# SchNet interaction block: filters, gather, scatter-add, output layer, layer norm

A Trainium2 kernel in raw Bass, and a series of changes to it. Each change is traced through the code, then its result is given.

`prepare` computes h = x W_in + b into DRAM, zeroes four `agg` replicas and builds per-group index tables; its engines other than tensor end the block with waits on their own work. `edges` walks quads of 512 edges: tensor computes filters, one-hot gathers and duplicate-merging products, scalar the softplus parts, vector the masks, targets and messages, and gpsimd scatter-adds each of a quad's four tiles into its own replica. `finish` sums the replicas, applies the output layer, softplus, the residual and the normalisation. Engines are ordered by counting semaphores: in `edges` and `finish` most start with a credit of 4, so `after(k)` = k + 5 means quads 0 to k are done, and a wait `after(k - n)` mostly guards a ring of n slots. Most loops run `passes` trips of four quads and then a `rest`, with some stages one or two quads ahead.

## The inputs

The reference program's inputs, by name, type and shape:

~~~text
x: float32 [12500, 128]
src: int32 [400000]
dst: int32 [400000]
edge_attr_20: float32 [400000, 20]
edge_weight: float32 [400000]
L0_gnn_W_in: float32 [128, 128]
L0_gnn_b_in: float32 [128]
L0_gnn_W_f: float32 [128, 20]
L0_gnn_b_f: float32 [128]
L0_gnn_W_out: float32 [128, 128]
L0_gnn_b_out: float32 [128]
~~~

## The kernel

This version passes the check below.

~~~python
from contextlib import ExitStack
import concourse.bass as bass
from concourse import mybir
ALU = mybir.AluOpType
ACT = mybir.ActivationFunctionType
AX_X = mybir.AxisListType.X
F32 = mybir.dt.float32
BF16 = mybir.dt.bfloat16
I32 = mybir.dt.int32
P = 128
QUAD = 4
QE = QUAD * P
GROUP = 2
GT = GROUP * QUAD
GE = GROUP * QE
REPLICAS = QUAD
EPS = 1e-5
C_SRC, C_WEIGHT, C_DUMMY, C_NODE = 0, GT, 2 * GT, 3 * GT
COLS = 3 * GT + 1
CREDIT = 4
HS = 5
def after(k):
    return k + CREDIT + 1
def quad_of(i, j):
    return i * (2 * GROUP) + j
def group_of(i, j):
    return i * 2 + j // GROUP
def prepare(nc, t):
    A_, S = t["dram"], t["sbuf"]
    cols_all, dst_all, ident, tri = S["cols_all"], S["dst_all"], S["ident"], S["tri"]
    nodes_pad, tiles, groups = t["nodes_pad"], t["tiles"], t["groups"]
    blocks = -(-groups // P)
    hi_mask = (-(-t["nodes"] // P) * P - 1)
    hi_mask = (1 << hi_mask.bit_length()) - P
    nq = nodes_pad // QE
    passes = nq // HS
    assert nq % HS == 0 and hi_mask < (1 << 15)
    with ExitStack() as ctx:
        def sb(name, shape, dt):
            return ctx.enter_context(nc.sbuf_tensor(f"{name}_sb", shape, dt))
        def sem(name):
            return ctx.enter_context(nc.semaphore(f"{name}_sem"))
        nat = sb("nat", [P, 2, tiles], I32)
        hi_int = sb("hi_int", [P, tiles], I32)
        hi_row = sb("hi_row", [P, 2, tiles], BF16)
        lo_row = sb("lo_row", [P, 2, tiles], BF16)
        src_col = sb("src_col", [P, tiles], I32)
        w_col = sb("w_col", [P, tiles], F32)
        dst_g = sb("dst_g", [P, blocks, GE], I32)
        least = sb("least", [P, blocks], F32)
        most = sb("most", [P, blocks], F32)
        span = sb("span", [P, blocks], F32)
        wide = sb("wide", [P, blocks], F32)
        wide_any = sb("wide_any", [P, 1], F32)
        base_int = sb("base_int", [P, blocks], I32)
        base_bc = sb("base_bc", [P, groups], I32)
        part_i = sb("part_i", [P, 1], I32)
        part = sb("part", [P, 1], F32)
        dummy = sb("dummy_row", [P, 1], F32)
        ones_col = sb("ones_col", [P, 1], F32)
        ones_sq = sb("ones_sq", [P, P], F32)
        zeros = sb("zeros", [P, nodes_pad // 8], F32)
        xT = sb("xT", [P, HS, QE], F32)
        h_sb = sb("h_sb", [P, HS, QE], F32)
        w_in = sb("w_in", [P, P], F32)
        b_in = sb("b_in", [P, P], F32)
        h_ps = ctx.enter_context(nc.psum_tensor("h_ps", [P, HS, QE], F32))
        flag_ps = ctx.enter_context(nc.psum_tensor("flag_ps", [P, QE], F32))
        dstg_in, nat_in, dnat_in = sem("dstg_in"), sem("nat_in"), sem("dnat_in")
        col_in, w_in_sem, wts_in, tab_in = sem("col_in"), sem("w_in_sem"), sem("wts_in"), sem("tab_in")
        xT_in = [sem(f"xT_in{s}") for s in range(HS)]
        h_out = [sem(f"h_out{s}") for s in range(HS)]
        rows_out, base_out, base_in, basebc_in = (sem("rows_out"), sem("base_out"), sem("base_in"),
                                                  sem("basebc_in"))
        zeroed, zeros_set, part_set, dummy_set = sem("zeroed"), sem("zeros_set"), sem("part_set"), sem("dummy_set")
        consts_set, lims_set, lims_done, span_done = (sem("consts_set"), sem("lims_set"), sem("lims_done"),
                                                      sem("span_done"))
        base_done, flag_mm, flag_done, hi_masked = sem("base_done"), sem("flag_mm"), sem("flag_done"), sem("hi_masked")
        hi_done, lo_done, cols_set, h_mm, h_done = (sem("hi_done"), sem("lo_done"), sem("cols_set"), sem("h_mm"),
                                                    sem("h_done"))
        iota_done, attr_ones, sel_zero, sel_set = (sem("iota_done"), sem("attr_ones"), sem("sel_zero"),
                                                   sem("sel_set"))
        masks_base, masks_done, weights_set = sem("masks_base"), sem("masks_done"), sem("weights_set")
        block = ctx.enter_context(nc.Block())
        @block.sync
        def _(sp):
            for b in range(blocks):
                n = min(P, groups - b * P)
                sp.dma_start(dst_g[0:n, b, :], A_["dst_g"][b * P:b * P + n]).then_inc(dstg_in, 16)
            sp.dma_start(w_in[:], A_["w_inT"]).then_inc(wts_in, 16)
            sp.dma_start(b_in[:], A_["b_in"]).then_inc(wts_in, 16)
            sp.dma_start(nat[:, 0, :], A_["src_nat"]).then_inc(nat_in, 16)
            sp.dma_start(nat[:, 1, :], A_["dst_nat"]).then_inc(dnat_in, 16)
            sp.dma_start(src_col[:], A_["src_col"]).then_inc(col_in, 16)
            sp.dma_start(w_col[:], A_["w_col"]).then_inc(w_in_sem, 16)
            sp.dma_start(dst_all[:], A_["dst_col"]).then_inc(tab_in, 16)
            sp.dma_start(S["w_f"][:], A_["w_fT"]).then_inc(tab_in, 16)
            sp.dma_start(S["w_out"][:], A_["w_outT"]).then_inc(tab_in, 16)
            sp.dma_start(S["b_out"][:], A_["b_out"]).then_inc(tab_in, 16)
            def load_x(i, s, again):
                if again:
                    sp.wait_ge(h_mm, i * HS + (s + 1 - HS))
                sp.dma_start(xT[:, s, :], A_["xT"][:, bass.ds(i * (HS * QE) + s * QE, QE)]).then_inc(xT_in[s], 16)
            for s in range(HS):
                load_x(0, s, False)
            sp.wait_ge(base_done, 1)
            for b in range(blocks):
                n = min(P, groups - b * P)
                sp.dma_start(A_["bases"][b * P:b * P + n], base_int[0:n, b:b + 1]).then_inc(base_out, 16)
            with sp.Fori(1, passes) as i:
                for s in range(HS):
                    load_x(i, s, True)
            sp.wait_ge(base_out, 16 * blocks)
            bases_row = A_["bases"].rearrange("g a -> a g")
            sp.dma_start(S["base_row"][:], bases_row[:, 0:groups]).then_inc(base_in, 16)
            sp.dma_start(base_bc[:], bases_row[:, 0:groups].broadcast_to([P, groups])).then_inc(basebc_in, 16)
            sp.wait_ge(hi_done, 2)
            sp.wait_ge(lo_done, 2)
            for a in range(2):
                for r, half in ((2 * a, hi_row), (2 * a + 1, lo_row)):
                    sp.dma_start(A_["rows"][r].rearrange("(p c) -> p c", p=P), half[:, a, :]).then_inc(rows_out, 16)
            sp.wait_ge(rows_out, 64)
            sp.wait_ge(base_in, 16)
            sp.wait_ge(tab_in, 64)
        @block.gpsimd
        def _(pool):
            nc.gpsimd.memset(zeros[:], 0.0).then_inc(zeros_set, 1)
            nc.gpsimd.iota(part_i[:], pattern=[[0, 1]], base=0, channel_multiplier=1).then_inc(iota_done, 1)
            nc.gpsimd.memset(ones_sq[:], 1.0).then_inc(masks_base, 1)
            pool.wait_ge(zeros_set, 1)
            step = nodes_pad // 8
            for q in range(8):
                for r in range(REPLICAS):
                    flat = A_["agg"][r].rearrange("(p a) f -> p (a f)", p=P)
                    n = nodes_pad // 8
                    pool.dma_start(flat[:, q * n:(q + 1) * n], zeros[:]).then_inc(zeroed, 16)
            pool.wait_ge(masks_base, 1)
            nc.gpsimd.affine_select(out=tri[:], in_=ones_sq[:], compare_op=ALU.is_ge, fill=0.0, base=0,
                                    pattern=[[-1, P]], channel_multiplier=1).then_inc(masks_done, 1)
            nc.gpsimd.affine_select(out=ident[:], in_=ones_sq[:], compare_op=ALU.is_equal, fill=0.0, base=0,
                                    pattern=[[-1, P]], channel_multiplier=1).then_inc(masks_done, 1)
            pool.wait_ge(w_in_sem, 16)
            nc.gpsimd.tensor_copy(cols_all[:, :, C_WEIGHT:C_WEIGHT + GT],
                                  w_col[:].rearrange("p (g t) -> p g t", t=GT)).then_inc(weights_set, 1)
            pool.wait_ge(weights_set, 1)
            pool.wait_ge(masks_done, 2)
            pool.wait_ge(zeroed, 16 * 8 * REPLICAS)
        @block.scalar
        def _(act):
            def store_h(i, s):
                act.wait_ge(h_done, i * HS + (s + 1))
                rows = A_["h"][bass.ds(i * (HS * QE) + s * QE, QE)].rearrange("(p t) f -> p (t f)", t=QUAD)
                act.dma_start(rows, h_sb[:, s, :]).then_inc(h_out[s], 16)
            with act.Fori(0, passes) as i:
                for s in range(HS):
                    store_h(i, s)
            for a in range(2):
                act.wait_ge(hi_masked, a + 1)
                nc.scalar.copy(hi_row[:, a, :], hi_int[:]).then_inc(hi_done, 1)
            for s in range(HS):
                act.wait_ge(h_out[s], 16 * passes)
        @block.tensor
        def _(pe):
            pe.wait_ge(wts_in, 32)
            def products(i, s, again):
                pe.wait_ge(xT_in[s], i * 16 + 16)
                if again:
                    pe.wait_ge(h_done, i * HS + (s + 1 - HS))
                x_s = xT[:, s, :].rearrange("k (p t) -> k p t", t=QUAD)
                for q in range(QUAD):
                    mm = nc.tensor.matmul(h_ps[:, s, q * P:(q + 1) * P], x_s[:, :, q], w_in[:], start=True, stop=True)
                mm.then_inc(h_mm, 1)
            for s in range(HS):
                products(0, s, False)
            with pe.Fori(1, passes) as i:
                for s in range(HS):
                    products(i, s, True)
            pe.wait_ge(span_done, 3)
            nc.tensor.matmul(flag_ps[0:1, 0:1], wide_any[:], ones_col[:], start=True, stop=True).then_inc(flag_mm, 1)
        @block.vector
        def _(dve):
            nc.vector.memset(least[:], 0.0).then_inc(lims_set, 1)
            nc.vector.memset(most[:], 0.0).then_inc(lims_set, 1)
            nc.vector.memset(ones_col[:], 1.0)
            nc.vector.memset(S["ones_row"][:], 1.0)
            nc.vector.memset(S["half"][:], 0.5)
            nc.vector.memset(S["minus_half"][:], -0.5)
            nc.vector.memset(S["attr"][:], 1.0)
            nc.vector.memset(S["sel_src"][:], 0.0).then_inc(sel_zero, 1)
            nc.vector.memset(S["sel_dst"][:], 1.0).then_inc(sel_zero, 1)
            dve.wait_ge(sel_zero, 2)
            nc.vector.memset(S["sel_src"][0:2, :], 1.0)
            nc.vector.memset(S["sel_dst"][0:2, :], 0.0).then_inc(sel_set, 1)
            dve.wait_ge(dstg_in, 16 * blocks)
            dve.wait_ge(lims_set, 2)
            for b in range(blocks):
                n = min(P, groups - b * P)
                nc.vector.tensor_reduce(least[0:n, b:b + 1], dst_g[0:n, b, :], AX_X, ALU.min).then_inc(lims_done, 1)
                nc.vector.tensor_reduce(most[0:n, b:b + 1], dst_g[0:n, b, :], AX_X, ALU.max).then_inc(lims_done, 1)
            dve.wait_ge(lims_done, 2 * blocks)
            nc.vector.tensor_copy(base_int[:], least[:]).then_inc(base_done, 1)
            nc.vector.tensor_tensor(span[:], most[:], least[:], ALU.subtract).then_inc(span_done, 1)
            dve.wait_ge(span_done, 1)
            nc.vector.tensor_scalar(wide[:], span[:], float(P - 1), None, ALU.is_gt).then_inc(span_done, 1)
            dve.wait_ge(span_done, 2)
            nc.vector.tensor_reduce(wide_any[:], wide[:], AX_X, ALU.add).then_inc(span_done, 1)
            def split(a, arrived):
                dve.wait_ge(arrived, 16)
                if a:
                    dve.wait_ge(hi_done, a)
                nc.vector.tensor_scalar(hi_int[:], nat[:, a, :], hi_mask, None, ALU.bitwise_and).then_inc(hi_masked, 1)
                dve.wait_ge(hi_masked, a + 1)
                nc.vector.tensor_tensor(lo_row[:, a, :], nat[:, a, :], hi_int[:], ALU.subtract).then_inc(lo_done, 1)
            def add_bias(i, s, again):
                dve.wait_ge(h_mm, i * HS + (s + 1))
                if again:
                    dve.wait_ge(h_out[s], i * 16)
                nc.vector.tensor_tensor(h_sb[:, s, :].rearrange("p (t f) -> p t f", t=QUAD),
                                        h_ps[:, s, :].rearrange("p (t f) -> p t f", t=QUAD),
                                        b_in[:].rearrange("p (a f) -> p a f", a=1).broadcast_to([P, QUAD, P]),
                                        ALU.add).then_inc(h_done, 1)
            dve.wait_ge(wts_in, 32)
            for s in range(HS):
                add_bias(0, s, False)
            with dve.Fori(1, passes) as i:
                for s in range(HS):
                    add_bias(i, s, True)
            split(0, nat_in)
            dve.wait_ge(iota_done, 1)
            nc.vector.tensor_copy(part[:], part_i[:]).then_inc(part_set, 1)
            dve.wait_ge(part_set, 1)
            nc.vector.tensor_scalar(dummy[:], part[:], float(t["nodes"]), None, ALU.add).then_inc(dummy_set, 1)
            dve.wait_ge(col_in, 16)
            nc.vector.tensor_copy(cols_all[:, :, C_SRC:C_SRC + GT],
                                  src_col[:].rearrange("p (g t) -> p g t", t=GT)).then_inc(cols_set, 1)
            dve.wait_ge(dummy_set, 1)
            nc.vector.tensor_scalar(cols_all[:, :, C_DUMMY:C_DUMMY + GT],
                                    src_col[:].rearrange("p (g t) -> p g t", t=GT), -1.0, dummy[:, 0:1],
                                    ALU.mult, ALU.add).then_inc(cols_set, 1)
            split(1, dnat_in)
            dve.wait_ge(flag_mm, 1)
            nc.vector.tensor_copy(S["flag"][:], flag_ps[0:1, 0:1]).then_inc(flag_done, 1)
            dve.wait_ge(basebc_in, 16)
            nc.vector.tensor_scalar(cols_all[:, :, C_NODE], base_bc[:], part[:, 0:1], None,
                                    ALU.add).then_inc(cols_set, 1)
            dve.wait_ge(cols_set, 3)
            dve.wait_ge(flag_done, 1)
            dve.wait_ge(sel_set, 1)
def edges(nc, t):
    A_, S = t["dram"], t["sbuf"]
    cols_all, dst_all, ident, tri = S["cols_all"], S["dst_all"], S["ident"], S["tri"]
    groups = t["groups"]
    quads = groups * GROUP
    passes = (groups - 1) // 2
    rest = quads - 4 * passes
    with ExitStack() as ctx:
        def sb(name, shape, dt):
            return ctx.enter_context(nc.sbuf_tensor(f"{name}_sb", shape, dt))
        def psum(name, shape):
            return ctx.enter_context(nc.psum_tensor(name, shape, F32))
        def sem(name):
            return ctx.enter_context(nc.semaphore(f"{name}_sem"))
        attr = S["attr"]
        KA = attr.shape[0]
        rows = sb("rows", [4, 2, GE], BF16)
        window = sb("window", [P, 2, P], F32)
        cols = sb("cols", [P, 2, COLS], F32)
        dst_i = sb("dst_i", [P, 2, GT], I32)
        onehot = sb("onehot", [P, 2, QE], F32)
        merge = sb("merge", [P, 2, QE], F32)
        count = sb("count", [P, 2, QUAD], F32)
        moved = sb("moved", [P, 2, QUAD], F32)
        target = sb("target", [P, 4, QUAD], I32)
        size = sb("size", [P, 2, QE], F32)
        expo = sb("expo", [P, 2, QE], F32)
        logp = sb("logp", [P, 2, QE], F32)
        filt = sb("filt", [P, QE], F32)
        gath = sb("gath", [P, 2, QE], F32)
        msg = sb("msg", [P, 2, QE], F32)
        stage = sb("stage", [P, 4, QE], F32)
        src_ps = psum("src_ps", [P, QE])
        dst_ps = psum("dst_ps", [P, QE])
        filt_ps = psum("filt_ps", [P, 2, QE])
        gath_ps = psum("gath_ps", [P, 2, QE])
        sum_ps = psum("sum_ps", [P, 2, QE])
        loads_in = [sem(f"loads_in{s}") for s in range(2)]
        gathered = [sem(f"gathered{s}") for s in range(2)]
        scattered = [sem(f"scattered{r}") for r in range(REPLICAS)]
        spread_done = sem("spread_done")
        onehot_done = sem("onehot_done")
        merge_done = sem("merge_done")
        target_done = sem("target_done")
        gather_done = sem("gather_done")
        linear_done = sem("linear_done")
        size_done, exp_done, log_done = sem("size_done"), sem("exp_done"), sem("log_done")
        filt_done = sem("filt_done")
        msg_done = sem("msg_done")
        sum_done = sem("sum_done")
        stage_done = sem("stage_done")
        landed = sem("landed")
        rows_asked = sem("rows_asked")
        moved_done = sem("moved_done")
        cols_done = sem("cols_done")
        block = ctx.enter_context(nc.Block())
        def both_ways(eng, body):
            wide = eng.value_load(S["flag"][0:1, 0:1], min_val=0, max_val=groups)
            with eng.If(wide == 0):
                body(True)
            with eng.Else():
                body(False)
        def steps(eng, step, local, head=()):
            for j in head:
                step(0, j, local)
            with eng.Fori(0, passes) as i:
                for j in range(4):
                    step(i, j, local)
            for j in range(rest):
                step(passes, j, local, last=True)
        def beyond(j, last):
            return last and j >= rest
        @block.sync
        def _(sp):
            def load(i, g, local):
                s = g % 2
                group = i * 2 + g
                sp.wait_ge(linear_done, after((group - 2) * GROUP + 1))
                sp.wait_ge(spread_done, after((group - 2) * GROUP + 1))
                sp.dma_start(attr[0:KA - 1, s, :], A_["attrT"][:, bass.ds(group * GE, GE)]).then_inc(loads_in[s], 16)
                sp.dma_start(rows[:, s, :], A_["rows"][:, bass.ds(group * GE, GE)]).then_inc(loads_in[s], 16)
                if local:
                    sp.wait_ge(gather_done, after((group - 2) * GROUP + 1))
                    base = sp.value_load(S["base_row"][0:1, bass.ds(group, 1)], min_val=0, max_val=t["nodes"] - 1)
                    sp.dma_start(window[:, s, :], A_["h"][bass.ds(base, P)]).then_inc(loads_in[s], 16)
            def body(local):
                with sp.Fori(0, passes) as i:
                    for g in range(2):
                        load(i, g, local)
                for g in range(rest // GROUP):
                    load(passes, g, local)
            both_ways(sp, body)
        def loads(local):
            return 48 if local else 32
        @block.tensor
        def _(pe):
            for s in (spread_done, gather_done, linear_done, sum_done):
                pe.sem_inc(s, CREDIT)
            def arrived(i, j, local):
                pe.wait_ge(loads_in[(j // GROUP) % 2], (i + (j // GROUP) // 2 + 1) * loads(local))
            def spread(i, j, local):
                k, g, e = quad_of(i, j), (j // GROUP) % 2, (j % GROUP) * QE
                arrived(i, j, local)
                pe.wait_ge(merge_done, after(k - 1))
                nc.tensor.matmul(src_ps[:], S["sel_src"][:], rows[:, g, e:e + QE], start=True, stop=True)
                if local:
                    pe.wait_ge(onehot_done, after(k - 1))
                mm = nc.tensor.matmul(dst_ps[:], S["sel_dst"][:], rows[:, g, e:e + QE], start=True, stop=True)
                mm.then_inc(spread_done, 1)
            def linear(i, j, local):
                k, g, e = quad_of(i, j), (j // GROUP) % 2, (j % GROUP) * QE
                arrived(i, j, local)
                pe.wait_ge(filt_done, after(k - 2))
                for q in range(QUAD):
                    mm = nc.tensor.matmul(filt_ps[:, j % 2, q * P:(q + 1) * P], attr[:, g, e + q * P:e + (q + 1) * P],
                                          S["w_f"][:], start=True, stop=True)
                mm.then_inc(linear_done, 1)
            def gather(i, j, local):
                k, g = quad_of(i, j), (j // GROUP) % 2
                pe.wait_ge(onehot_done, after(k))
                pe.wait_ge(msg_done, after(k - 2))
                for q in range(QUAD):
                    mm = nc.tensor.matmul(gath_ps[:, j % 2, q * P:(q + 1) * P], onehot[:, j % 2, q * P:(q + 1) * P],
                                          window[:, g, :], start=True, stop=True)
                mm.then_inc(gather_done, 1)
            def merge_sources(i, j):
                k = quad_of(i, j)
                pe.wait_ge(merge_done, after(k))
                pe.wait_ge(msg_done, after(k))
                pe.wait_ge(stage_done, after(k - 2))
                for q in range(QUAD):
                    sl = slice(q * P, (q + 1) * P)
                    mm = nc.tensor.matmul(sum_ps[:, j % 2, sl], merge[:, j % 2, sl], msg[:, j % 2, sl],
                                          start=True, stop=True)
                mm.then_inc(sum_done, 1)
            def step(i, j, local, last=False):
                if local and not beyond(j + 1, last):
                    gather(i, j + 1, local)
                if not beyond(j + 2, last):
                    spread(i, j + 2, local)
                    linear(i, j + 2, local)
                if j >= 0:
                    merge_sources(i, j)
            def body(local):
                spread(0, 0, local)
                linear(0, 0, local)
                steps(pe, step, local, head=(-1,))
            both_ways(pe, body)
        @block.vector
        def _(dve):
            for s in (onehot_done, merge_done, target_done, filt_done, msg_done, moved_done, cols_done):
                dve.sem_inc(s, CREDIT)
            def begin(i, j, local):
                k, s, g, c = quad_of(i, j), j % 2, (j // GROUP) % 2, (j % GROUP) * QUAD
                group = group_of(i, j)
                if j % GROUP == 0:
                    dve.wait_ge(msg_done, after(k - 3))
                    if not local:
                        nc.vector.tensor_copy(dst_i[:, g, :], dst_all[:, bass.ds(group * GT, GT)])
                    nc.vector.tensor_copy(cols[:, g, :], cols_all[:, bass.ds(group, 1), :].rearrange("p a c -> p (a c)")
                                          ).then_inc(cols_done, 1)
                dve.wait_ge(cols_done, after(group))
                dve.wait_ge(spread_done, after(k))
                if local:
                    dve.wait_ge(gather_done, after(k - 2))
                    nc.vector.tensor_scalar(onehot[:, s, :], dst_ps[:], cols[:, g, C_NODE:C_NODE + 1], None,
                                            ALU.is_equal).then_inc(onehot_done, 1)
                dve.wait_ge(sum_done, after(k - 2))
                for q in range(QUAD):
                    sl = slice(q * P, (q + 1) * P)
                    ins = nc.vector.scalar_tensor_tensor(out=merge[:, s, sl], in0=src_ps[:, sl],
                                                         scalar=cols[:, g, C_SRC + c + q:C_SRC + c + q + 1],
                                                         in1=tri[:], op0=ALU.is_equal, op1=ALU.mult,
                                                         accum_out=count[:, s, q:q + 1])
                ins.then_inc(merge_done, 1)
            def targets_a(i, j):
                k, s, g, c = quad_of(i, j), j % 2, (j // GROUP) % 2, (j % GROUP) * QUAD
                dve.wait_ge(merge_done, after(k))
                nc.vector.scalar_tensor_tensor(out=moved[:, s, :], in0=count[:, s, :], scalar=1.5,
                                               in1=cols[:, g, C_DUMMY + c:C_DUMMY + c + QUAD],
                                               op0=ALU.is_gt, op1=ALU.mult).then_inc(moved_done, 1)
            def targets_b(i, j):
                k, s, g, c = quad_of(i, j), j % 2, (j // GROUP) % 2, (j % GROUP) * QUAD
                dve.wait_ge(moved_done, after(k))
                dve.wait_ge(landed, after(k - 4) * QUAD)
                nc.vector.tensor_tensor(target[:, j % 4, :], moved[:, s, :], cols[:, g, C_SRC + c:C_SRC + c + QUAD],
                                        ALU.add).then_inc(target_done, 1)
            def softplus(i, j):
                k, s = quad_of(i, j), j % 2
                dve.wait_ge(log_done, after(k))
                dve.wait_ge(msg_done, after(k - 1))
                nc.vector.scalar_tensor_tensor(out=filt[:], in0=filt_ps[:, s, :], scalar=0.0, in1=logp[:, s, :],
                                               op0=ALU.max, op1=ALU.add).then_inc(filt_done, 1)
            def messages(i, j, local):
                k, s, g, c = quad_of(i, j), j % 2, (j // GROUP) % 2, (j % GROUP) * QUAD
                dve.wait_ge(filt_done, after(k))
                if local:
                    dve.wait_ge(gather_done, after(k))
                else:
                    dve.wait_ge(gathered[s], (i * 2 + j // 2 + 1) * (16 * QUAD))
                dve.wait_ge(sum_done, after(k - 2))
                rows_of_h = gath_ps if local else gath
                for q in range(QUAD):
                    sl = slice(q * P, (q + 1) * P)
                    ins = nc.vector.scalar_tensor_tensor(out=msg[:, s, sl], in0=filt[:, sl],
                                                         scalar=cols[:, g, C_WEIGHT + c + q:C_WEIGHT + c + q + 1],
                                                         in1=rows_of_h[:, s, sl], op0=ALU.mult, op1=ALU.mult)
                ins.then_inc(msg_done, 1)
            def step(i, j, local, last=False):
                more = not beyond(j + 1, last)
                if more:
                    begin(i, j + 1, local)
                if j >= 0:
                    softplus(i, j)
                if more:
                    targets_a(i, j + 1)
                if j >= 0:
                    messages(i, j, local)
                if more:
                    targets_b(i, j + 1)
            both_ways(dve, lambda local: steps(dve, step, local, head=(-1,)))
        @block.scalar
        def _(act):
            for s in (size_done, exp_done, log_done, stage_done):
                act.sem_inc(s, CREDIT)
            def chain(i, j):
                k, s = quad_of(i, j), j % 2
                act.wait_ge(linear_done, after(k))
                act.wait_ge(exp_done, after(k - 2))
                nc.scalar.activation(size[:, s, :], filt_ps[:, s, :], ACT.Abs).then_inc(size_done, 1)
                act.wait_ge(size_done, after(k))
                act.wait_ge(log_done, after(k - 2))
                nc.scalar.activation(expo[:, s, :], size[:, s, :], ACT.Exp, scale=-1.0).then_inc(exp_done, 1)
                act.wait_ge(exp_done, after(k))
                act.wait_ge(filt_done, after(k - 2))
                nc.scalar.activation(logp[:, s, :], expo[:, s, :], ACT.Ln, bias=S["half"][:, 0:1],
                                     scale=0.5).then_inc(log_done, 1)
            def stage_sums(i, j):
                k = quad_of(i, j)
                act.wait_ge(sum_done, after(k))
                act.wait_ge(landed, after(k - 4) * QUAD)
                nc.scalar.copy(stage[:, j % 4, :], sum_ps[:, j % 2, :]).then_inc(stage_done, 1)
            def step(i, j, local, last=False):
                if not beyond(j + 1, last):
                    chain(i, j + 1)
                if j >= 0:
                    stage_sums(i, j)
            nc.scalar.preload_act_table_set("natural_log_exp_and_others")
            both_ways(act, lambda local: steps(act, step, local, head=(-1,)))
        @block.gpsimd
        def _(pool):
            pool.sem_inc(landed, CREDIT * QUAD)
            def gather_rows(i, j):
                k, s, g, c = quad_of(i, j), j % 2, (j // GROUP) % 2, (j % GROUP) * QUAD
                pool.wait_ge(cols_done, after(group_of(i, j)))
                pool.wait_ge(msg_done, after(k - 2))
                pool.sem_inc(rows_asked, 1)
                for q in range(QUAD):
                    nc.gpsimd.indirect_dma_start(
                        gath[:, s, q * P:(q + 1) * P], None, A_["h"],
                        bass.IndirectOffsetOnAxis(ap=dst_i[:, g, c + q:c + q + 1], axis=0)).then_inc(gathered[s], 16)
            def add(i, j, first):
                k = quad_of(i, j)
                pool.wait_ge(target_done, after(k))
                pool.wait_ge(stage_done, after(k))
                for q in range(QUAD):
                    if not first:
                        pool.wait_ge(scattered[q], k * 16)
                        pool.sem_inc(landed, 1)
                    nc.gpsimd.indirect_dma_start(
                        A_["agg"][q], bass.IndirectOffsetOnAxis(ap=target[:, j % 4, q:q + 1], axis=0),
                        stage[:, j % 4, q * P:(q + 1) * P], None, compute_op=ALU.add).then_inc(scattered[q], 16)
            def step(i, j, local, last=False, first=False):
                if not local and not beyond(j + 1, last):
                    gather_rows(i, j + 1)
                add(i, j, first)
            def body(local):
                if not local:
                    gather_rows(0, 0)
                for j in range(4):
                    step(0, j, local, first=(j == 0))
                with pool.Fori(1, passes) as i:
                    for j in range(4):
                        step(i, j, local)
                for j in range(rest):
                    step(passes, j, local, last=True)
                for q in range(REPLICAS):
                    pool.wait_ge(scattered[q], 16 * quads)
            both_ways(pool, body)
def finish(nc, t):
    A_, S = t["dram"], t["sbuf"]
    ident = S["ident"]
    nodes = t["nodes"]
    nq = -(-nodes // QE)
    passes = (nq - 2) // 4
    rest = nq - 4 * passes
    tail = nodes - (nq - 1) * QE
    assert tail % QUAD == 0
    NIN = REPLICAS + 1
    with ExitStack() as ctx:
        def sb(name, shape, dt=F32):
            return ctx.enter_context(nc.sbuf_tensor(f"{name}_sb", shape, dt))
        def psum(name, shape):
            return ctx.enter_context(nc.psum_tensor(name, shape, F32))
        def sem(name):
            return ctx.enter_context(nc.semaphore(f"{name}_sem"))
        part_sum = sb("part_sum", [P, 4, REPLICAS, QE])
        x_in = sb("x_in", [P, 4, QE])
        pair_a = sb("pair_a", [P, 2, QE])
        pair_b = sb("pair_b", [P, 2, QE])
        aggT = sb("aggT", [P, 2, QE])
        size = sb("n_size", [P, 2, QE])
        expo = sb("n_expo", [P, 2, QE])
        logp = sb("n_logp", [P, 2, QE])
        soft = sb("soft", [P, QE])
        res = sb("res", [P, QE])
        stats = sb("stats", [P, QUAD, 6])
        moments = sb("moments", [P, 2, QUAD, 2])
        rstd = sb("rstd", [P, 2, QUAD])
        varep = sb("varep", [P, 2, QUAD])
        normed = sb("normed", [P, 4, QE])
        aggT_ps = psum("aggT_ps", [P, 2, QE])
        out_ps = psum("out_ps", [P, 2, QE])
        parts_in = [sem(f"parts_in{s}") for s in range(4)]
        stored = [sem(f"stored{s}") for s in range(4)]
        pair_a_done, pair_b_done = sem("pair_a_done"), sem("pair_b_done")
        turned, turned_sb, linear_done = sem("turned"), sem("turned_sb"), sem("n_linear_done")
        size_done, exp_done, log_done = sem("n_size_done"), sem("n_exp_done"), sem("n_log_done")
        soft_done, res_done, stats_done, moments_done = (sem("soft_done"), sem("res_done"), sem("stats_done"),
                                                         sem("moments_done"))
        varep_done, rstd_done, norm_done = sem("varep_done"), sem("rstd_done"), sem("norm_done")
        block = ctx.enter_context(nc.Block())
        def steps(eng, step, head=()):
            for j in head:
                step(0, j)
            with eng.Fori(0, passes) as i:
                for j in range(4):
                    step(i, j)
            for j in range(rest):
                step(passes, j, last=True)
        def beyond(j, last):
            return last and j >= rest
        @block.sync
        def _(sp):
            def step(i, j, last=False):
                k, s = quad_of(i, j), j % 4
                n = tail // QUAD if last and j == rest - 1 else P
                at = bass.ds(k * QE, n * QUAD)
                sp.wait_ge(pair_a_done, after(k - 4))
                sp.wait_ge(pair_b_done, after(k - 4))
                for r in range(REPLICAS):
                    sp.dma_start(part_sum[:, s, r, :], A_["agg"][r][bass.ds(k * QE, QE)].rearrange(
                        "(p t) f -> p (t f)", t=QUAD)).then_inc(parts_in[s], 16)
                sp.wait_ge(res_done, after(k - 4))
                sp.dma_start(x_in[0:n, s, :], A_["x"][at].rearrange("(p t) f -> p (t f)", t=QUAD)
                             ).then_inc(parts_in[s], 16)
            steps(sp, step)
        @block.gpsimd
        def _(pool):
            for s in (pair_b_done, rstd_done):
                pool.sem_inc(s, CREDIT)
            def add_pair(i, j):
                k, s = quad_of(i, j), j % 4
                pool.wait_ge(parts_in[s], (i + j // 4 + 1) * (16 * NIN))
                pool.wait_ge(turned, after(k - 2))
                nc.gpsimd.tensor_tensor(pair_b[:, j % 2, :], part_sum[:, s, 2, :], part_sum[:, s, 3, :],
                                        ALU.add).then_inc(pair_b_done, 1)
            def step(i, j, last=False):
                if not beyond(j + 2, last):
                    add_pair(i, j + 2)
                k = quad_of(i, j)
                pool.wait_ge(varep_done, after(k))
                nc.gpsimd.tensor_tensor(rstd[:, j % 2, :], varep[:, j % 2, :], S["minus_half"][:],
                                        ALU.pow).then_inc(rstd_done, 1)
            add_pair(0, 0)
            add_pair(0, 1)
            steps(pool, step)
        @block.tensor
        def _(pe):
            for s in (turned, linear_done):
                pe.sem_inc(s, CREDIT)
            def turn(i, j):
                k, s = quad_of(i, j), j % 2
                pe.wait_ge(pair_a_done, after(k))
                pe.wait_ge(pair_b_done, after(k))
                pe.wait_ge(turned_sb, after(k - 2))
                for q in range(QUAD):
                    sl = slice(q * P, (q + 1) * P)
                    nc.tensor.matmul(aggT_ps[:, s, sl], pair_a[:, s, sl], ident[:], start=True, stop=False)
                    mm = nc.tensor.matmul(aggT_ps[:, s, sl], pair_b[:, s, sl], ident[:], start=False, stop=True)
                mm.then_inc(turned, 1)
            def linear(i, j):
                k, s = quad_of(i, j), j % 2
                pe.wait_ge(turned_sb, after(k))
                pe.wait_ge(soft_done, after(k - 2))
                for q in range(QUAD):
                    sl = slice(q * P, (q + 1) * P)
                    nc.tensor.matmul(out_ps[:, s, sl], aggT[:, s, sl], S["w_out"][:], start=True, stop=False)
                    mm = nc.tensor.matmul(out_ps[:, s, sl], S["ones_row"][:], S["b_out"][:], start=False, stop=True)
                mm.then_inc(linear_done, 1)
            def step(i, j, last=False):
                if not beyond(j + 1, last):
                    turn(i, j + 1)
                if j >= 0:
                    linear(i, j)
            steps(pe, step, head=(-1,))
        @block.scalar
        def _(act):
            nc.scalar.preload_act_table_set("natural_log_exp_and_others")
            for s in (turned_sb, size_done, exp_done, log_done):
                act.sem_inc(s, CREDIT)
            def copy_turned(i, j):
                k, s = quad_of(i, j), j % 2
                act.wait_ge(turned, after(k))
                act.wait_ge(linear_done, after(k - 2))
                nc.scalar.copy(aggT[:, s, :], aggT_ps[:, s, :]).then_inc(turned_sb, 1)
            def chain(i, j):
                k, s = quad_of(i, j), j % 2
                act.wait_ge(linear_done, after(k))
                act.wait_ge(exp_done, after(k - 2))
                nc.scalar.activation(size[:, s, :], out_ps[:, s, :], ACT.Abs).then_inc(size_done, 1)
                act.wait_ge(size_done, after(k))
                act.wait_ge(log_done, after(k - 2))
                nc.scalar.activation(expo[:, s, :], size[:, s, :], ACT.Exp, scale=-1.0).then_inc(exp_done, 1)
                act.wait_ge(exp_done, after(k))
                act.wait_ge(soft_done, after(k - 2))
                nc.scalar.activation(logp[:, s, :], expo[:, s, :], ACT.Ln, bias=S["half"][:, 0:1],
                                     scale=0.5).then_inc(log_done, 1)
            def store(i, j, last=False):
                k, s = quad_of(i, j), j % 4
                n = tail // QUAD if last and j == rest - 1 else P
                act.wait_ge(norm_done, after(k))
                act.dma_start(A_["out"][bass.ds(k * QE, n * QUAD)].rearrange("(p t) f -> p (t f)", t=QUAD),
                              normed[0:n, s, :]).then_inc(stored[s], 16)
            def step(i, j, last=False):
                if not beyond(j + 1, last):
                    copy_turned(i, j + 1)
                if j >= 0:
                    chain(i, j)
                    store(i, j, last)
            steps(act, step, head=(-1,))
            for s in range(4):
                act.wait_ge(stored[s], 16 * -(-(nq - s) // 4))
        @block.vector
        def _(dve):
            for s in (pair_a_done, soft_done, res_done, stats_done, moments_done, varep_done, norm_done):
                dve.sem_inc(s, CREDIT)
            def add_pair(i, j):
                k, s = quad_of(i, j), j % 4
                dve.wait_ge(parts_in[s], (i + j // 4 + 1) * (16 * NIN))
                dve.wait_ge(turned, after(k - 2))
                nc.vector.tensor_tensor(pair_a[:, j % 2, :], part_sum[:, s, 0, :], part_sum[:, s, 1, :],
                                        ALU.add).then_inc(pair_a_done, 1)
            def normalise(i, j, again, add_next):
                k, s = quad_of(i, j), j % 2
                dve.wait_ge(log_done, after(k))
                dve.wait_ge(res_done, after(k - 1))
                nc.vector.scalar_tensor_tensor(out=soft[:], in0=out_ps[:, s, :], scalar=0.0, in1=logp[:, s, :],
                                               op0=ALU.max, op1=ALU.add).then_inc(soft_done, 1)
                dve.wait_ge(soft_done, after(k))
                dve.wait_ge(norm_done, after(k - 1))
                nc.vector.tensor_tensor(res[:], soft[:], x_in[:, j % 4, :], ALU.add).then_inc(res_done, 1)
                dve.wait_ge(res_done, after(k))
                for q in range(QUAD):
                    ins = nc.vector.bn_stats(stats[:, q, :], res[:, q * P:(q + 1) * P])
                ins.then_inc(stats_done, 1)
                dve.wait_ge(stats_done, after(k))
                if add_next:
                    add_pair(i, j + 2)
                for q in range(QUAD):
                    ins = nc.vector.bn_aggr(moments[:, s, q, :], stats[:, q, :])
                ins.then_inc(moments_done, 1)
                dve.wait_ge(moments_done, after(k))
                nc.vector.tensor_scalar(varep[:, s, :], moments[:, s, :, 1], EPS, None, ALU.add).then_inc(varep_done, 1)
                dve.wait_ge(rstd_done, after(k))
                if again:
                    dve.wait_ge(stored[j % 4], (i + j // 4) * 16)
                for q in range(QUAD):
                    sl = slice(q * P, (q + 1) * P)
                    ins = nc.vector.tensor_scalar(normed[:, j % 4, sl], res[:, sl], moments[:, s, q, 0:1],
                                                  rstd[:, s, q:q + 1], ALU.subtract, ALU.mult)
                ins.then_inc(norm_done, 1)
            def step(i, j, last=False, again=True):
                normalise(i, j, again, add_next=not beyond(j + 2, last))
            add_pair(0, 0)
            add_pair(0, 1)
            for j in range(4):
                step(0, j, again=False)
            with dve.Fori(1, passes) as i:
                for j in range(4):
                    step(i, j)
            for j in range(rest):
                step(passes, j, last=True)
def schnet_block(nc, xT, x, dst_g, src_nat, dst_nat, src_col, dst_col, w_col, attrT, w_inT, b_in, w_fT, w_outT,
                 b_out, out):
    nodes = x.shape[0]
    groups = dst_g.shape[0]
    edges_pad = groups * GE
    nodes_pad = xT.shape[1]
    KA = w_fT.shape[0]
    assert nodes_pad >= nodes + P
    with ExitStack() as ctx:
        def sb(name, shape, dt=F32):
            return ctx.enter_context(nc.sbuf_tensor(f"{name}_sb", shape, dt))
        dram = dict(xT=xT, x=x, dst_g=dst_g, src_nat=src_nat, dst_nat=dst_nat, src_col=src_col, dst_col=dst_col,
                    w_col=w_col, attrT=attrT, w_inT=w_inT, b_in=b_in, w_fT=w_fT, w_outT=w_outT, b_out=b_out, out=out)
        dram["h"] = nc.dram_tensor("h", (nodes_pad, P), F32, kind="Internal").ap()
        dram["rows"] = nc.dram_tensor("index_rows", (4, edges_pad), BF16, kind="Internal").ap()
        dram["bases"] = nc.dram_tensor("bases", (-(-groups // P) * P, 1), I32, kind="Internal").ap()
        dram["agg"] = [nc.dram_tensor(f"agg{r}", (nodes_pad, P), F32, kind="Internal").ap() for r in range(REPLICAS)]
        sbuf = dict(
            cols_all=sb("cols_all", [P, groups, COLS]),
            dst_all=sb("dst_all", [P, groups * GT], I32),
            attr=sb("attr", [KA, 2, GE]),
            ident=sb("ident", [P, P]),
            tri=sb("tri", [P, P]),
            w_f=sb("w_f", [KA, P]),
            w_out=sb("w_out", [P, P]),
            b_out=sb("b_out", [1, P]),
            ones_row=sb("ones_row", [1, P]),
            half=sb("half", [P, 1]),
            minus_half=sb("minus_half", [P, QUAD]),
            sel_src=sb("sel_src", [4, P], BF16),
            sel_dst=sb("sel_dst", [4, P], BF16),
            base_row=sb("base_row", [1, groups], I32),
            flag=sb("flag", [1, 1], I32),
        )
        t = dict(dram=dram, sbuf=sbuf, nodes=nodes, nodes_pad=nodes_pad, groups=groups, tiles=groups * GT)
        prepare(nc, t)
        edges(nc, t)
        finish(nc, t)
def layouts(x, src, dst, edge_attr_20, edge_weight, L0_gnn_W_in, L0_gnn_b_in, L0_gnn_W_f, L0_gnn_b_f, L0_gnn_W_out,
            L0_gnn_b_out):
    import numpy as np
    nodes, E = x.shape[0], src.shape[0]
    groups = -(-E // GE)
    pad = groups * GE - E
    nodes_pad = -(-(nodes + P) // (HS * QE)) * (HS * QE)
    src = np.pad(np.asarray(src), (0, pad), mode="edge")
    dst = np.pad(np.asarray(dst), (0, pad), mode="edge")
    w = np.pad(np.asarray(edge_weight), (0, pad))
    attr = np.pad(np.asarray(edge_attr_20), ((0, pad), (0, 0)))
    c = np.ascontiguousarray
    return {
        "xT": c(np.pad(np.asarray(x), ((0, nodes_pad - nodes), (0, 0))).T),
        "x": c(x),
        "dst_g": c(dst.reshape(groups, GE)),
        "src_nat": c(src.reshape(P, -1)),
        "dst_nat": c(dst.reshape(P, -1)),
        "src_col": c(src.reshape(-1, P).T),
        "dst_col": c(dst.reshape(-1, P).T),
        "w_col": c(w.reshape(-1, P).T),
        "attrT": c(attr.T),
        "w_inT": c(np.asarray(L0_gnn_W_in).T),
        "b_in": c(np.tile(np.asarray(L0_gnn_b_in)[None, :], (P, 1))),
        "w_fT": c(np.concatenate([np.asarray(L0_gnn_W_f).T, np.asarray(L0_gnn_b_f)[None, :]])),
        "w_outT": c(np.asarray(L0_gnn_W_out).T),
        "b_out": c(np.asarray(L0_gnn_b_out)[None, :]),
    }
def kernel(**inputs):
    import concourse.bacc as _bacc
    from concourse.bass_utils import run_bass_kernel_spmd as _run
    nc = _bacc.Bacc("TRN2", target_bir_lowering=False, num_devices=1)
    arrays = {f"in_{n}": a for n, a in layouts(**inputs).items()}
    args = [nc.dram_tensor(n, a.shape, mybir.dt.from_np(a.dtype), kind="ExternalInput").ap() for n, a in arrays.items()]
    out = nc.dram_tensor("out", inputs["x"].shape, F32, kind="ExternalOutput").ap()
    schnet_block(nc, *args, out)
    return _run(nc, [arrays], core_ids=[0]).results[0]["out"]
~~~

## The check

Each version is built for the chip and then run in the instruction-level simulator with its race detector on. The run must end, and the outputs must be finite and agree with the reference within bounds. A version can fail by a data race (a PSUM bank conflict among them), a semaphore race, a deadlock, NaN or inf, wrong values, a read of memory that it has not written, or a refusal by the build. The simulator fills memory that was never written with NaN and refuses most reads of bytes that still belong to an earlier tile.

## Change 1, to the kernel above

~~~diff
--- before.py
+++ after.py
@@ -298,7 +298,6 @@
         sum_done = sem("sum_done")
         stage_done = sem("stage_done")
         landed = sem("landed")
-        rows_asked = sem("rows_asked")
         moved_done = sem("moved_done")
         cols_done = sem("cols_done")
         block = ctx.enter_context(nc.Block())
@@ -404,6 +403,9 @@
                 if j % GROUP == 0:
                     dve.wait_ge(msg_done, after(k - 3))
                     if not local:
+                        for r in range(2):
+                            pass
+                        dve.wait_ge(landed, after(k - 4))
                         nc.vector.tensor_copy(dst_i[:, g, :], dst_all[:, bass.ds(group * GT, GT)])
                     nc.vector.tensor_copy(cols[:, g, :], cols_all[:, bass.ds(group, 1), :].rearrange("p a c -> p (a c)")
                                           ).then_inc(cols_done, 1)
@@ -430,7 +432,7 @@
             def targets_b(i, j):
                 k, s, g, c = quad_of(i, j), j % 2, (j // GROUP) % 2, (j % GROUP) * QUAD
                 dve.wait_ge(moved_done, after(k))
-                dve.wait_ge(landed, after(k - 4) * QUAD)
+                dve.wait_ge(landed, after(k - 4))
                 nc.vector.tensor_tensor(target[:, j % 4, :], moved[:, s, :], cols[:, g, C_SRC + c:C_SRC + c + QUAD],
                                         ALU.add).then_inc(target_done, 1)
             def softplus(i, j):
@@ -486,23 +488,21 @@
             def stage_sums(i, j):
                 k = quad_of(i, j)
                 act.wait_ge(sum_done, after(k))
-                act.wait_ge(landed, after(k - 4) * QUAD)
+                act.wait_ge(landed, after(k - 4))
                 nc.scalar.copy(stage[:, j % 4, :], sum_ps[:, j % 2, :]).then_inc(stage_done, 1)
             def step(i, j, local, last=False):
                 if not beyond(j + 1, last):
                     chain(i, j + 1)
                 if j >= 0:
                     stage_sums(i, j)
-            nc.scalar.preload_act_table_set("natural_log_exp_and_others")
             both_ways(act, lambda local: steps(act, step, local, head=(-1,)))
         @block.gpsimd
         def _(pool):
-            pool.sem_inc(landed, CREDIT * QUAD)
+            pool.sem_inc(landed, CREDIT)
             def gather_rows(i, j):
                 k, s, g, c = quad_of(i, j), j % 2, (j // GROUP) % 2, (j % GROUP) * QUAD
                 pool.wait_ge(cols_done, after(group_of(i, j)))
                 pool.wait_ge(msg_done, after(k - 2))
-                pool.sem_inc(rows_asked, 1)
                 for q in range(QUAD):
                     nc.gpsimd.indirect_dma_start(
                         gath[:, s, q * P:(q + 1) * P], None, A_["h"],
@@ -514,7 +514,8 @@
                 for q in range(QUAD):
                     if not first:
                         pool.wait_ge(scattered[q], k * 16)
-                        pool.sem_inc(landed, 1)
+                        if q == QUAD - 1:
+                            pool.sem_inc(landed, 1)
                     nc.gpsimd.indirect_dma_start(
                         A_["agg"][q], bass.IndirectOffsetOnAxis(ap=target[:, j % 4, q:q + 1], axis=0),
                         stage[:, j % 4, q * P:(q + 1) * P], None, compute_op=ALU.add).then_inc(scattered[q], 16)
@@ -605,7 +606,7 @@
             steps(sp, step)
         @block.gpsimd
         def _(pool):
-            for s in (pair_b_done, rstd_done):
+            for s in (pair_b_done, varep_done, rstd_done):
                 pool.sem_inc(s, CREDIT)
             def add_pair(i, j):
                 k, s = quad_of(i, j), j % 4
@@ -617,6 +618,9 @@
                 if not beyond(j + 2, last):
                     add_pair(i, j + 2)
                 k = quad_of(i, j)
+                pool.wait_ge(moments_done, after(k))
+                nc.gpsimd.tensor_scalar(varep[:, j % 2, :], moments[:, j % 2, :, 1], EPS, None,
+                                        ALU.add).then_inc(varep_done, 1)
                 pool.wait_ge(varep_done, after(k))
                 nc.gpsimd.tensor_tensor(rstd[:, j % 2, :], varep[:, j % 2, :], S["minus_half"][:],
                                         ALU.pow).then_inc(rstd_done, 1)
@@ -654,7 +658,6 @@
             steps(pe, step, head=(-1,))
         @block.scalar
         def _(act):
-            nc.scalar.preload_act_table_set("natural_log_exp_and_others")
             for s in (turned_sb, size_done, exp_done, log_done):
                 act.sem_inc(s, CREDIT)
             def copy_turned(i, j):
@@ -691,7 +694,7 @@
                 act.wait_ge(stored[s], 16 * -(-(nq - s) // 4))
         @block.vector
         def _(dve):
-            for s in (pair_a_done, soft_done, res_done, stats_done, moments_done, varep_done, norm_done):
+            for s in (pair_a_done, soft_done, res_done, stats_done, moments_done, norm_done):
                 dve.sem_inc(s, CREDIT)
             def add_pair(i, j):
                 k, s = quad_of(i, j), j % 4
~~~

The change counts `landed` once per quad, adds a `landed` wait before the `dst_i` copy, drops `rows_asked` and the table preloads, and adds a `varep` computation and the `varep_done` credit to gpsimd in `finish`. Two things are to be checked: whether every `landed` wait uses the unit that `add` counts in, and whether `varep_done` rises once per quad, after that quad's only write of `varep`.

`add` waits for `scattered[q]` to reach `k * 16` for q = 0 to 3 and raises `landed` at `q == QUAD - 1`, so `landed` is 4 + k once quad k has passed. The waits in `begin`, `targets_b` and `stage_sums` ask for `after(k - 4)` = k + 1 = 4 + (k - 3), the increment made when quads 0 to k - 4 have landed. All three use the unit that `add` counts in.

gpsimd now issues `nc.gpsimd.tensor_scalar(varep[:, j % 2, :], moments[:, j % 2, :, 1], EPS, None,` behind `pool.wait_ge(moments_done, after(k))`. `normalise` still issues its own `nc.vector.tensor_scalar` into `varep[:, s, :]` behind `dve.wait_ge(moments_done, after(k))`. For quad 0 both wait for `moments_done` at 5, and both then write `varep[:, 0, :]`. Neither waits for the other before writing, so two engines write one slot with no order between them.

`varep_done` also rises by 2 per quad. After quad 0 it is 4 + 2 = 6, already quad 1's value, so `pool.wait_ge(varep_done, after(k))` stops proving quad 1's write. The unordered writes of quad 0 come before that: a data race.

Verdict: it fails with a data race.

Result: the version failed with a data race.

~~~text
RaceCondition: Single-core race (core 0)
WRITE(varep_sb) without proper synchronization with prior op WRITE(varep_sb) which is DVE instruction #9847, but this WRITE is only synchronized with DVE instructions through #9846.
Prior Instruction I-2855 : DVE TensorScalarPtr wait:S[moments_done_sem]>=5 out=[dt.float32@varep_sb_set:[[8, 128], [1, 4]]] in=[dt.float32@moments_sb_set+1:[[16, 128], [2, 4]], 0.00001] op0=AluOpType.add reverse0=False op1=AluOpType.bypass reverse1=False apply_transpose=False is_tensor_scalar_addr=False is_scalar_tensor_tensor=False is_tensor_tensor_scan=False negate_second_output=False  update:S[varep_done_sem]++1
[cut]
~~~

## Change 2, to the kernel above

~~~diff
--- before.py
+++ after.py
@@ -486,7 +486,7 @@
             def stage_sums(i, j):
                 k = quad_of(i, j)
                 act.wait_ge(sum_done, after(k))
-                act.wait_ge(landed, after(k - 4) * QUAD)
+                act.wait_ge(landed, after(k - 4))
                 nc.scalar.copy(stage[:, j % 4, :], sum_ps[:, j % 2, :]).then_inc(stage_done, 1)
             def step(i, j, local, last=False):
                 if not beyond(j + 1, last):
~~~

The change lowers the value of `landed` that `stage_sums` waits for from `after(k - 4) * QUAD` to `after(k - 4)`, with the credit and the increments unchanged. Two things are to be checked: whether the four scatters of quad k-4 have finished reading `stage[:, j % 4, :]` before the copy rewrites it, and whether `sum_done` for quad k follows the `landed` wait in `targets_b` for that quad.

`landed` starts at 16, and `add` raises it four times per quad from quad 1, each time after `pool.wait_ge(scattered[q], k * 16)`. A value of 16 + 4(k - 3) therefore means that all four scatters of quads 0 to k - 4 have finished. `stage_sums` now asks for only k + 1, which the starting 16 satisfies through quad 15. Alone, this wait does not hold back the rewrite of `stage[:, j % 4, :]`, so the order has to come from `sum_done`.

`targets_b` keeps `dve.wait_ge(landed, after(k - 4) * QUAD)`, which is 4k + 4 = 16 + 4(k - 3). For quad 4 that is 20, reached once quad 0's four scatters are done. The vector engine issues `targets_b` for quad k in step k - 1 and `messages` for quad k in step k, behind it in the same stream.

`merge_sources` waits for `msg_done` at `after(k)` before it raises `sum_done`, and `stage_sums` waits for `sum_done` at `after(k)`. The copy therefore follows the vector engine's full `landed` wait, and slot j % 4 is free. A lower threshold is also met no later, so it closes no circle.

Verdict: it passes the check.

Result: the version passed the check.

## Change 3, to the kernel above

~~~diff
--- before.py
+++ after.py
@@ -493,11 +493,10 @@
                     chain(i, j + 1)
                 if j >= 0:
                     stage_sums(i, j)
-            nc.scalar.preload_act_table_set("natural_log_exp_and_others")
             both_ways(act, lambda local: steps(act, step, local, head=(-1,)))
         @block.gpsimd
         def _(pool):
-            pool.sem_inc(landed, CREDIT * QUAD)
+            pool.sem_inc(landed, CREDIT)
             def gather_rows(i, j):
                 k, s, g, c = quad_of(i, j), j % 2, (j // GROUP) % 2, (j % GROUP) * QUAD
                 pool.wait_ge(cols_done, after(group_of(i, j)))
~~~

The change removes the activation table preload from `edges` and lowers the starting credit of `landed` from `CREDIT * QUAD` to `CREDIT`. Two things are to be checked: whether the `landed` value that `targets_b` and `stage_sums` wait for can be reached before `add` needs their results, and whether the `Abs`, `Exp` and `Ln` activations in `chain` still run with a table set that holds them.

`add` raises `landed` only under `if not first:`, so quad 0 adds nothing and quad 1 is the first to add. `landed` now starts at 4. `targets_b` asks for `after(k - 4) * QUAD` = 4(k + 1): 4 for quad 0, which is met, and 8 for quad 1.

The first increments stand in `add` for quad 1, behind `pool.wait_ge(target_done, after(k))`, which needs 6. `target_done` holds its credit of 4 plus quad 0's one, 5. The sixth comes from the `tensor_tensor` in `targets_b` of quad 1, the instruction waiting for `landed` at 8. The vector engine waits for gpsimd and gpsimd for the vector engine. On the local path, `begin` for quad 2 never runs, so `onehot_done` stays at 6 while `gather` wants 7. Tensor then never merges quad 1, and `stage_sums` waits for `sum_done` at 6 with 5.

As for the tables, the Trainium skill's page ScalarE: Activation LUTs says a compiler pass puts a load before every activation that needs one, so `chain` keeps valid sets. The circle over `landed` remains, and the run cannot end.

Verdict: it deadlocks.

Result: the version deadlocked.

~~~text
DeadlockException: Deadlock detected!
simulate(): machine quiescent with 6 timeline(s) still parked — deadlock:
  Core 0: DVE waits for PL, PL waits for DVE.
  The program has branches, so an instruction said to be still to come may never run.
  Core 0: DVE is stuck at I-1022 (TensorTensor, kernel.py:434): landed_sem (Sem166) is 4 and must be >= 8. PL I-1647 (EventSemaphore, just before kernel.py:517) would add 1, but comes 1 instruction after I-1646, where PL is stuck; 71 more instructions would add to it.
  Core 0: PL is stuck at I-1646 (EventSemaphore, just before kernel.py:517): target_done_sem (Sem156) is 5 and must be >= 6. DVE I-1022 (TensorTensor, kernel.py:434) would add 1, but DVE is stuck at it; 10 more instructions would add to it.
[cut]
~~~

## Change 4, on top of change 2

~~~diff
--- before.py
+++ after.py
@@ -404,6 +404,9 @@
                 if j % GROUP == 0:
                     dve.wait_ge(msg_done, after(k - 3))
                     if not local:
+                        for r in range(2):
+                            pass
+                        dve.wait_ge(landed, after(k - 4))
                         nc.vector.tensor_copy(dst_i[:, g, :], dst_all[:, bass.ds(group * GT, GT)])
                     nc.vector.tensor_copy(cols[:, g, :], cols_all[:, bass.ds(group, 1), :].rearrange("p a c -> p (a c)")
                                           ).then_inc(cols_done, 1)
@@ -430,7 +433,7 @@
             def targets_b(i, j):
                 k, s, g, c = quad_of(i, j), j % 2, (j // GROUP) % 2, (j % GROUP) * QUAD
                 dve.wait_ge(moved_done, after(k))
-                dve.wait_ge(landed, after(k - 4) * QUAD)
+                dve.wait_ge(landed, after(k - 4))
                 nc.vector.tensor_tensor(target[:, j % 4, :], moved[:, s, :], cols[:, g, C_SRC + c:C_SRC + c + QUAD],
                                         ALU.add).then_inc(target_done, 1)
             def softplus(i, j):
@@ -493,16 +496,14 @@
                     chain(i, j + 1)
                 if j >= 0:
                     stage_sums(i, j)
-            nc.scalar.preload_act_table_set("natural_log_exp_and_others")
             both_ways(act, lambda local: steps(act, step, local, head=(-1,)))
         @block.gpsimd
         def _(pool):
-            pool.sem_inc(landed, CREDIT * QUAD)
+            pool.sem_inc(landed, CREDIT)
             def gather_rows(i, j):
                 k, s, g, c = quad_of(i, j), j % 2, (j // GROUP) % 2, (j % GROUP) * QUAD
                 pool.wait_ge(cols_done, after(group_of(i, j)))
                 pool.wait_ge(msg_done, after(k - 2))
-                pool.sem_inc(rows_asked, 1)
                 for q in range(QUAD):
                     nc.gpsimd.indirect_dma_start(
                         gath[:, s, q * P:(q + 1) * P], None, A_["h"],
@@ -514,7 +515,8 @@
                 for q in range(QUAD):
                     if not first:
                         pool.wait_ge(scattered[q], k * 16)
-                        pool.sem_inc(landed, 1)
+                        if q == QUAD - 1:
+                            pool.sem_inc(landed, 1)
                     nc.gpsimd.indirect_dma_start(
                         A_["agg"][q], bass.IndirectOffsetOnAxis(ap=target[:, j % 4, q:q + 1], axis=0),
                         stage[:, j % 4, q * P:(q + 1) * P], None, compute_op=ALU.add).then_inc(scattered[q], 16)
@@ -605,7 +607,7 @@
             steps(sp, step)
         @block.gpsimd
         def _(pool):
-            for s in (pair_b_done, rstd_done):
+            for s in (pair_b_done, varep_done, rstd_done):
                 pool.sem_inc(s, CREDIT)
             def add_pair(i, j):
                 k, s = quad_of(i, j), j % 4
@@ -617,6 +619,9 @@
                 if not beyond(j + 2, last):
                     add_pair(i, j + 2)
                 k = quad_of(i, j)
+                pool.wait_ge(moments_done, after(k))
+                nc.gpsimd.tensor_scalar(varep[:, j % 2, :], moments[:, j % 2, :, 1], EPS, None,
+                                        ALU.add).then_inc(varep_done, 1)
                 pool.wait_ge(varep_done, after(k))
                 nc.gpsimd.tensor_tensor(rstd[:, j % 2, :], varep[:, j % 2, :], S["minus_half"][:],
                                         ALU.pow).then_inc(rstd_done, 1)
@@ -654,7 +659,6 @@
             steps(pe, step, head=(-1,))
         @block.scalar
         def _(act):
-            nc.scalar.preload_act_table_set("natural_log_exp_and_others")
             for s in (turned_sb, size_done, exp_done, log_done):
                 act.sem_inc(s, CREDIT)
             def copy_turned(i, j):
@@ -691,7 +695,7 @@
                 act.wait_ge(stored[s], 16 * -(-(nq - s) // 4))
         @block.vector
         def _(dve):
-            for s in (pair_a_done, soft_done, res_done, stats_done, moments_done, varep_done, norm_done):
+            for s in (pair_a_done, soft_done, res_done, stats_done, moments_done, norm_done):
                 dve.sem_inc(s, CREDIT)
             def add_pair(i, j):
                 k, s = quad_of(i, j), j % 4
@@ -713,13 +717,11 @@
                     ins = nc.vector.bn_stats(stats[:, q, :], res[:, q * P:(q + 1) * P])
                 ins.then_inc(stats_done, 1)
                 dve.wait_ge(stats_done, after(k))
+                for q in range(QUAD):
+                    ins = nc.vector.bn_aggr(moments[:, s, q, :], stats[:, q, :])
+                ins.then_inc(moments_done, 1)
                 if add_next:
                     add_pair(i, j + 2)
-                for q in range(QUAD):
-                    ins = nc.vector.bn_aggr(moments[:, s, q, :], stats[:, q, :])
-                ins.then_inc(moments_done, 1)
-                dve.wait_ge(moments_done, after(k))
-                nc.vector.tensor_scalar(varep[:, s, :], moments[:, s, :, 1], EPS, None, ALU.add).then_inc(varep_done, 1)
                 dve.wait_ge(rstd_done, after(k))
                 if again:
                     dve.wait_ge(stored[j % 4], (i + j // 4) * 16)
~~~

The change counts `landed` once per quad with matching credit, adds a `landed` wait before the `dst_i` copy, drops `rows_asked` and the preloads, and moves `varep` to gpsimd with `bn_aggr` ahead of `add_pair`. Two things are to be checked: whether `moments_done` and `rstd_done` order every access to `moments`, `stats` and `varep`, and whether each `landed` increment follows all four scatters of a quad.

The fourth `bn_aggr` of quad k raises `moments_done`. gpsimd waits for that, makes the only write of `varep[:, j % 2, :]`, waits for `varep_done`, reads the slot with `ALU.pow` and raises `rstd_done`. So `dve.wait_ge(rstd_done, after(k))` stands behind the reads of `stats` and gpsimd's reads of `moments` and `varep`, and quad k + 1's `bn_stats` may rewrite the single `stats`. Slots return at quad k + 2. By then `dve.wait_ge(norm_done, after(k - 1))`, met in quad k + 1, has closed quad k's `normed` reads of `moments` and `rstd`, and gpsimd's new `moments_done` wait carries that order to its writes of `varep` and `rstd`.

`landed` starts at 4 and rises once per quad, from quad 1 on, at `q == QUAD - 1`, after the waits for q = 0 to 3 on `scattered[q]` at `k * 16`. All three readers ask for `after(k - 4)` = 4 + (k - 3), so quads 0 to k - 4 have landed whole.

The wait before the `dst_i` copy needs `add` of quad k - 3, hence that quad's targets and staged sums. `dve.wait_ge(msg_done, after(k - 3))` just above shows the vector engine has already issued its part, so no circle forms.

Verdict: it passes the check.

Result: the version passed the check.
